# A change to a kernel

A Trainium2 kernel in raw Bass. Each change is traced through the code before it is run; then its result is given, and at the end why.

## The inputs

From the reference program:

~~~python
kernel_name = 'mk_prb_d2_jaxref_r8_49e8df'
~~~

The reference program's inputs, by name, type and shape:

~~~text
L0_attn_x: float32 [16, 256, 128]
L0_attn_Wqkv: float32 [384, 128]
L0_attn_Wout: float32 [128, 128]
L0_ffn_wg: float32 [128, 8]
L0_ffn_W: float32 [8, 128, 128]
L0_ffn_b: float32 [8, 128]
L1_attn_Wqkv: float32 [384, 128]
L1_attn_bqkv: float32 [384]
L1_attn_Wout: float32 [128, 128]
L1_attn_bout: float32 [128]
L1_attn_Wgate: float32 [128, 128]
L1_attn_bgate: float32 [128]
L1_attn_pos_bias: float32 [38, 16]
L1_ffn_gate_w: float32 [128, 8]
L1_ffn_gate_b: float32 [8]
L1_ffn_w1: float32 [8, 128, 512]
L1_ffn_b1: float32 [8, 512]
L1_ffn_w2: float32 [8, 512, 128]
L1_ffn_b2: float32 [8, 128]
L1_ffn_ws1: float32 [128, 512]
L1_ffn_bs1: float32 [512]
L1_ffn_ws2: float32 [512, 128]
L1_ffn_bs2: float32 [128]
~~~

## The kernel

This version passes the check below. Parts that the changes do not touch are left out, as marked.

~~~python
from contextlib import ExitStack
import concourse.bass as bass
from concourse import mybir
F32 = mybir.dt.float32
BF16 = mybir.dt.bfloat16
I32 = mybir.dt.int32
ALU = mybir.AluOpType
ACT = mybir.ActivationFunctionType
AX = mybir.AxisListType
P = 128
B, T, D = 16, 256, 128
H, DK = 16, 8
NT = B * T // P
ST = 4
NS = NT // ST
SC = ST * P
E = 8
# ... lines 18 to 31 left out
LINE = 640
# ... lines 33 to 43 stand in the diff
            return ctx.enter_context(nc.sbuf_tensor(name, shape, dt))
# ... lines 45 to 51 stand in the diff
        flip = sb("flip", [P, P])
# ... lines 53 to 56 left out
        bcol = sb("bcol", [P, E * HC + HC + 3])
# ... lines 58 to 62 left out
        bdiag1 = sb("bdiag1", [4 * E + 1, ST, D])
        upper = sb("upper", [P, P])
        ones_sq = sb("ones_sq", [P, P])
        rank8 = sb("rank8", [P, E])
# ... lines 67 to 78 stand in the diff
        comb_s = sb("comb_s", [P, ST, E])
        combT = sb("combT", [4 * E + 1, P])
        acc = [sb(f"acc{i}", [P, ST, D]) for i in range(2)]
# ... lines 82 to 87 stand in the diff
        brow = egraw[0:E * HC + HC + 3, 0:P]
        eg = [sb(f"eg{u}", [P, T]) for u in range(2)]
# ... lines 90 to 103 left out
        xn = sb("xn", [P, ST, D])
        xnT = sb("xnT", [P, SC])
# ... lines 106 to 114 left out
        wide = [sb(f"wide{q}", [P, 4 * LW]) for q in range(4)]
# ... lines 116 to 118 left out
        psS = [ctx.enter_context(nc.psum_tensor(f"psS{i}", [P, 2, 512], F32)) for i in range(2)]
        psN = [ctx.enter_context(nc.psum_tensor(f"psN{i}", [P, 512], F32)) for i in range(2)]
        psA = ctx.enter_context(nc.psum_tensor("psA", [P, 512], F32))
        psB = ctx.enter_context(nc.psum_tensor("psB", [P, 512], F32))
# ... lines 123 to 125 left out
        newt, xn_done, xn_turned, xnT_done, xnT_kept = sem("newt"), sem("xn_done"), sem("xn_turned"), sem("xnT_done"), sem("xnT_kept")
        q_ps, k_ps, v_ps = sem("q_ps"), sem("k_ps"), sem("v_ps")
        hi_done, rest_done, mid_done, lo_done = sem("hi_done"), sem("rest_done"), sem("mid_done"), sem("lo_done")
        v_out, logits_out, vpad_done = sem("v_out"), sem("logits_out"), sem("vpad_done")
# ... lines 130 to 133 left out
        stored = sem("stored")
        masks_done, ones_done = sem("masks_done"), sem("ones_done")
        late_in, later_in, wt1_ps, wt1_done = sem("late_in"), sem("later_in"), sem("wt1_ps"), sem("wt1_done")
        lines_done, lines_in, tables_in = sem("lines_done"), sem("lines_in"), sem("tables_in")
        pos_in, key_ps, key_done = sem("pos_in"), sem("key_ps"), sem("key_done")
        query_ps, query_done, table_copied = sem("query_ps"), sem("query_done"), sem("table_copied")
        routing, loc_ps, route_exp, comb_done = sem("routing"), sem("loc_ps"), sem("route_exp"), sem("comb_done")
        stat_in, comb_s_done, combT_ps, combT_done = sem("stat_in"), sem("comb_s_done"), sem("combT_ps"), sem("combT_done")
        bias_ps, mix_ps, mixed, x1_kept = sem("bias_ps"), sem("mix_ps"), sem("mixed"), sem("x1_kept")
# ... lines 143 to 155 stand in the diff
            body(base, True, False)
            with engine.Fori(base + 1, base + NS - 1) as s:
                body(s, False, False)
            body(base + NS - 1, False, True)
        def spread_over(t, pattern):
            return bass.AP(tensor=t[:].tensor, offset=t[:].offset, ap=pattern)
        x_tiles = x.rearrange("b (t p) d -> p (b t) d", p=P)
        @block.sync
        def _(sp):
            sp.dma_start(X[:, 0:ST, :], x_tiles[:, 0:ST, :]).then_inc(x_first, 16)
            sp.dma_start(pbT[:], pos_bias.rearrange("o h -> h o"), allow_slow_non_contiguous=True).then_inc(pos_in, 16)
            sp.dma_start(wraw[:, 0:3, :], wqkv0.rearrange("(c p) d -> p c d", p=P)).then_inc(w_in, 16)
# ... lines 168 to 173 stand in the diff
                sp.dma_start(dst, src).then_inc(later_in, 16)
# ... lines 175 to 177 left out
            for i in range(2):
                late(acc[i][:], w_exp0[4 * i:4 * i + 4].rearrange("e f h -> f e h"))
            late(brow[0:E * HC, :], b1.rearrange("e (c p) -> (e c) p", p=P))
# ... lines 181 to 196 stand in the diff
                    for r, i in enumerate(which):
                        sp.dma_start(to[u][DK * r:DK * (r + 1), :, :],
                                     scr[i][:, u * T:(u + 1) * T].rearrange("(h d) t -> d h t", d=DK))\
# ... lines 200 to 203 left out
            by_key = bass.AP(tensor=scr_line.tensor, offset=scr_line.offset + T - (P - 1), ap=[[1, P], [LINE, H], [1, T]])
            sp.dma_start(btab[:, :, P:QW], by_key).then_inc(tables_in, 16)
            by_query = bass.AP(tensor=scr_line.tensor, offset=scr_line.offset + H * LINE + LINE - 2 * T,
# ... lines 207 to 215 stand in the diff
            later(wv1[:, P:P + E], gate_w)
            later(ws1_sb[:], ws1)
            later(ws2_sb[:], ws2.rearrange("(c p) n -> p c n", p=P))
            for t in range(ST):
                later(bdiag0[E * t:E * (t + 1), t, :], b_exp0)
                later(bdiag1[E * t:E * (t + 1), t, :], b2)
                later(bdiag1[4 * E:4 * E + 1, t, :], bs2.rearrange("(a n) -> a n", a=1))
            def body(s, first, last):
# ... lines 224 to 237 stand in the diff
            def load_maxima(u, n):
# ... lines 239 to 249 stand in the diff
            load_maxima(0, 0)
            def body1(s, first, last):
                if not last:
                    sp.wait_ge(mix_ps, E * (s - NS + 1))
# ... lines 254 to 260 stand in the diff
                if not last:
                    load_maxima(0, 2 * (s - NS) + 2)
# ... lines 263 to 279 stand in the diff
            pool.memset(ident[:], 0.0).then_inc(consts, 1)
            pool.memset(diagcap[:], CLIP_HI).then_inc(consts, 1)
            pool.memset(flip[:], 0.0).then_inc(consts, 1)
            pool.memset(ones_sq[:], 1.0).then_inc(consts, 1)
            pool.wait_ge(consts, 4)
            pool.affine_select(out=ident[:], in_=ident[:], compare_op=ALU.not_equal, fill=1.0, base=0,
                               pattern=[[-1, P]], channel_multiplier=1).then_inc(masks_done, 1)
            pool.affine_select(out=upper[:], in_=ones_sq[:], compare_op=ALU.is_gt, fill=0.0, base=0,
                               pattern=[[1, P]], channel_multiplier=-1).then_inc(masks_done, 1)
            pool.affine_select(out=flip[:], in_=flip[:], compare_op=ALU.not_equal, fill=1.0, base=-(P - 1),
                               pattern=[[1, P]], channel_multiplier=1).then_inc(masks_done, 1)
            both = diagcap[:].rearrange("p (a n) -> p a n", a=2)
            pool.affine_select(out=both, in_=both, compare_op=ALU.is_ge, fill=0.0, base=0,
                               pattern=[[0, 2], [1, P]], channel_multiplier=-1).then_inc(masks_done, 1)
# ... lines 294 to 299 stand in the diff
                pool.memset(qs[u][:].bitcast(F32)[0:SROWS], 0.0)
# ... lines 301 to 345 left out
            def body1(s, first, last):
# ... lines 347 to 351 left out
                gates(s + 1, 0, 2 * s + 1)
# ... lines 353 to 358 stand in the diff
                if layer[0]:
                    return x1[:, t, :]
                return X[:, bass.ds(step * ST + t, 1), :].rearrange("p a d -> p (a d)")
            layer = [0]
            def moments_of(step):
                for t in range(ST):
                    dve.bn_stats(stats[:, t, :], tokens(step, t)).then_inc(stat_done, 1)
                dve.wait_ge(stat_done, (step + 1) * ST)
# ... lines 367 to 369 left out
                dve.wait_ge(mom_done, (step + 1) * ST)
                dve.tensor_scalar(var_eps[:], moments[:, :, 1], EPS, None, ALU.add).then_inc(var_done, 1)
            def normalise(step):
                dve.wait_ge(pow_done, step + 1)
                dve.tensor_tensor(newton[:], rstd0[:], rstd0[:], ALU.mult).then_inc(newt, 1)
                dve.wait_ge(newt, 4 * step + 1)
                dve.tensor_tensor(newton[:], newton[:], var_eps[:], ALU.mult).then_inc(newt, 1)
                dve.wait_ge(newt, 4 * step + 2)
                dve.tensor_scalar(newton[:], newton[:], -0.5, 1.5, ALU.mult, ALU.add).then_inc(newt, 1)
# ... lines 379 to 384 stand in the diff
                last.then_inc(xn_done, 1)
            def split(step):
                for n, (w, ps) in enumerate((("q", psA), ("k", psB))):
                    dve.wait_ge(hi_done, 2 * step + n + 1)
                    if layer[0]:
                        dve.scalar_tensor_tensor(out=rest[w][:], in0=ps[:], scalar=bqkg[:, n:n + 1], in1=parts[w][0][:],
                                                 op0=ALU.add, op1=ALU.subtract).then_inc(rest_done, 1)
                    else:
                        dve.tensor_tensor(rest[w][:], ps[:], parts[w][0][:], ALU.subtract).then_inc(rest_done, 1)
# ... lines 394 to 477 left out
            count = [0]
            def link(instruction):
                count[0] += 1
                instruction.then_inc(routing, 1)
                dve.wait_ge(routing, count[0])
            def wide3(t):
                return spread_over(t, [[NT, P], [1, NT], [0, E]])
            def first_of(onehot, top, logits):
                ranks = spread_over(rank8, [[E, P], [0, NT], [1, E]])
                link(dve.tensor_tensor(onehot, logits, wide3(top), ALU.is_equal))
                link(dve.tensor_tensor(onehot, onehot, ranks, ALU.mult))
                link(dve.tensor_reduce(out=rs[3][:], in_=onehot, axis=AX.X, op=ALU.max))
                link(dve.tensor_tensor(onehot, onehot, wide3(rs[3]), ALU.is_equal))
            dve.wait_ge(logits_out, 2 * NS)
# ... lines 492 to 495 left out
            link(dve.tensor_tensor(rt[1], logit0[:], wide3(rs[0]), ALU.subtract))
            dve.wait_ge(route_exp, 1)
            link(dve.tensor_reduce(out=rs[1][:], in_=rt[1], axis=AX.X, op=ALU.add))
# ... lines 499 to 514 stand in the diff
            dve.wait_ge(comb_done, 1)
            layer[0] = 1
            def pick(at):
                dve.tensor_copy(comb_s[:], comb[:, bass.ds(at * ST, ST), :]).then_inc(comb_s_done, 1)
            def experts(at, dst):
# ... lines 520 to 525 left out
                for e in range(E):
                    ps = psA if e % 2 else psB
# ... lines 528 to 555 left out
            def negate(n):
# ... lines 557 to 566 left out
                dve.tensor_tensor(mparts[:, :, 2, :], mrest[:], mparts[:, :, 1, :], ALU.subtract).then_inc(neg_done, 1)
# ... lines 568 to 574 left out
            split(NS)
# ... lines 576 to 581 stand in the diff
                    pick(s - NS + 1)
# ... lines 583 to 586 left out
                    add_out_1(s - NS - 1)
# ... lines 588 to 596 stand in the diff
                    split(s + 1)
# ... lines 598 to 608 left out
            def add_layer1(u, at):
                dve.wait_ge(out_ps, 2 * (at + NS) + u + 1)
                dve.wait_ge(x1_kept, 16 * (at + 1))
                ps = psB if u else psA
                dst = X[:, bass.ds(ST * at + 2 * u, 2), :]
                dve.tensor_tensor(dst, dst, ps[:, 0:2 * D].rearrange("p (t d) -> p t d", t=2), ALU.add).then_inc(x_done, 1)
# ... lines 615 to 617 left out
                add_layer1(1, at)
# ... lines 619 to 665 stand in the diff
            act.activation(wT0[:].rearrange("p c d -> p (c d)"), psA[:], ACT.Copy).then_inc(wt_done, 1)
# ... lines 667 to 744 left out
            def combT_out(n):
                act.wait_ge(combT_ps, n + 1)
                if not (isinstance(n, int) and n == 0):
                    act.wait_ge(bias_ps, n)
                act.activation(combT[0:4 * E, :], psA[0:4 * E, 0:P], ACT.Copy).then_inc(combT_done, 1)
# ... lines 750 to 768 left out
            def body1(s, first, last):
                exps1(s, 0, 0)
# ... lines 771 to 776 stand in the diff
                exps1(s, 0, 3)
# ... lines 778 to 783 left out
                    maxima_out(0, 2 * (s - NS) + 2, s)
# ... lines 785 to 806 stand in the diff
# ... lines 807 to 944 left out
# ... lines 945 to 953 stand in the diff
                if q > 0:
                    pe.wait_ge(biased, n + 8 * u + 2 * q + half - 1)
                elif u == 0 and not first:
                    pe.wait_ge(biased, n + half - 1)
# ... lines 958 to 975 left out
            def turn_maxima(n):
# ... lines 977 to 981 left out
                for qt in range(2):
# ... lines 983 to 991 stand in the diff
            def experts(at):
                bias_and_comb(at, bdiag0)
                pe.wait_ge(stat_in, 16 * (at + 1))
                for e in range(E):
                    ps = psA if e % 2 else psB
                    if e == 1:
                        pe.wait_ge(bias_added, at + 1)
# ... lines 999 to 1029 left out
            def body1(s, first, last):
# ... lines 1031 to 1041 left out
                if not last:
                    if not first:
                        pe.wait_ge(x_done, 2 * s - 1)
# ... lines 1045 to 1050 stand in the diff
                    pe.wait_ge(mixed, E * (at + 2))
# ... lines 1052 to 1079 left out
            steps(pe, body1, NS)
# ... lines 1081 to 1122 stand in the diff
        "L1_ffn_bs2"]
# ... lines 1124 to 1137 left out
~~~

## The check

Each version is built for the chip and then run in the instruction-level simulator with its race detector on. The run must end, and the outputs must be finite and agree with the reference within bounds. A version can fail by a data race, a semaphore race, a deadlock, NaN or inf, wrong values, a read of memory that it has not written, or a refusal by the build. The simulator fills memory that was never written with NaN and refuses most reads of bytes that still belong to an earlier tile.

## Change 1, to the kernel above

~~~diff
--- before.py
+++ after.py
@@ -33,11 +33,17 @@
 HID = 512
 HC = HID // P
 LW = 4 * P
+SLOTS = 2 * P
+BLOCKS = 2 * B * T // SLOTS + E
+FRONT = NS // 2
 def build(nc, x, wqkv0, wout0, wg0, w_exp0, b_exp0, wqkv1, bqkv1, wout1, bout1, wgate1, bgate1, pos_bias,
           gate_w, gate_b, w1, b1, w2, b2, ws1, bs1, ws2, bs2, out):
     scr_q = nc.dram_tensor("scr_q", (3, P, SC), BF16, kind="Internal").ap()
     scr_k = nc.dram_tensor("scr_k", (3, P, SC), BF16, kind="Internal").ap()
     scr_line = nc.dram_tensor("scr_line", (2, H, LINE), F32, kind="Internal").ap()
+    scr_x = nc.dram_tensor("scr_x", (2 * NS, P, SC), F32, kind="Internal").ap()
+    x_slots = nc.dram_tensor("x_slots", (BLOCKS * SLOTS, D), F32, kind="Internal").ap()
+    y_slots = nc.dram_tensor("y_slots", (BLOCKS * SLOTS, D), F32, kind="Internal").ap()
     ctx = ExitStack()
     with ctx:
         def sb(name, shape, dt=F32):
@@ -45,7 +51,7 @@
         def sem(name):
             return ctx.enter_context(nc.semaphore(name))
         X = sb("X", [P, NT, D])
-        XNT = sb("XNT", [P, NT * P])
+        XN = sb("XN", [P, NT, D])
         logit0 = sb("logit0", [P, NT, E])
         ident = sb("ident", [P, P])
         ident16 = sb("ident16", [P, P], BF16)
@@ -67,12 +73,27 @@
         tables = sb("tables", [P, H * QW + H * T])
         btab = tables[:, 0:H * QW].rearrange("p (h c) -> p h c", h=H)
         btabq = tables[:, H * QW:H * (QW + T)].rearrange("p (h c) -> p h c", h=H)
-        w1_sb = tables[:, 0:E * HID].rearrange("p (e n) -> p e n", e=E)
-        w2_sb = tables[:, E * HID:2 * E * HID].rearrange("p (e c n) -> p e c n", e=E, c=HC)
+        at, block_bufs = 0, {}
+        for name, width in (("x", 2 * D), ("w1", HID), ("w2", HC * D), ("xT", SLOTS), ("y", 2 * D), ("b1", HC)):
+            for u in range(2):
+                block_bufs[name, u] = tables[:, at:at + width]
+                at += width
+        picked = tables[:, 0:2 * NT * D].rearrange("p (t k d) -> p t k d", k=2, d=D)
         ws1_sb = sb("ws1_sb", [P, HID])
         ws2_sb = sb("ws2_sb", [P, HC, D])
         pbT = sb("pbT", [H, len(OFFSETS)])
         lines = tables[0:H, 0:2 * LINE].rearrange("h (a c) -> h a c", a=2)
+        slot0 = sb("slot0", [P, E])
+        steps16 = sb("steps16", [P, B * T // SLOTS])
+        numbers = sb("numbers", [P, BLOCKS])
+        many = sb("many", [P, E, B * T // SLOTS])
+        filled = sb("filled", [P, E])
+        n_blocks = sb("n_blocks", [P, E])
+        ends = [sb(f"ends{i}", [P, E]) for i in range(2)]
+        passed = sb("passed", [P, BLOCKS, E])
+        block_e = sb("block_e", [P, BLOCKS])
+        block_at = sb("block_at", [P, BLOCKS], I32)
+        slots_at = sb("slots_at", [P, 2, NT], I32)
         xstat = sb("xstat", [P, SC])
         wraw = xstat[:].rearrange("p (c n) -> p c n", c=4)
         comb = sb("comb", [P, NT, E])
@@ -82,6 +103,7 @@
         x1 = acc[1]
         routes = sb("routes", [P, 3 * NT * E])
         rt = [routes[:, i * NT * E:(i + 1) * NT * E].rearrange("p (t e) -> p t e", e=E) for i in range(3)]
+        rt += [xstat[:, i * NT * E:(i + 1) * NT * E].rearrange("p (t e) -> p t e", e=E) for i in range(2)]
         wraw1 = routes[:, 0:5 * P].rearrange("p (c n) -> p c n", c=5)
         rs = [sb(f"rs{i}", [P, NT]) for i in range(4)]
         egraw = sb("egraw", [P, SC])
@@ -143,13 +165,17 @@
         gate_ps, eg_out, eg_done = sem("gate_ps"), sem("eg_out"), sem("eg_done")
         ranked, maxed, neg_done, negT_ps, negT_done = sem("ranked"), sem("maxed"), sem("neg_done"), sem("negT_ps"), sem("negT_done")
         neg_step, gated, lined, bias_added = sem("neg_step"), sem("gated"), sem("lined"), sem("bias_added")
-        y_banks = [psN[0], psN[1], psB]
-        ONEHOT_AT, SHIFTED_AT, SECOND_AT = 5, 6, 29
+        ONEHOT_AT, SHIFTED_AT, SECOND_AT, BOTH_AT = 5, 6, 30, 29
         WT1 = 6
         LATE, LATER = 9, 18
         m_in = [sem("m_in0"), sem("m_in1")]
         biased, exp1_done = sem("biased"), sem("exp1_done")
-        w_exp_in = [sem(f"w_exp_in{i}") for i in range(4)]
+        xn_kept, both_ps, slots_done, table_done = sem("xn_kept"), sem("both_ps"), sem("slots_done"), sem("table_done")
+        spare_in, slots_in = sem("spare_in"), sem("slots_in")
+        x_in, w2_in, y_stored, picked_in = ([sem(f"{n}{u}") for u in range(2)] for n in ("x_in", "w2_in", "y_stored", "picked_in"))
+        xb_turned, xb_done, b1_done, hidb_ps = sem("xb_turned"), sem("xb_done"), sem("b1_done"), sem("hidb_ps")
+        gelub_done, yb_ps, yb_done, summed = sem("gelub_done"), sem("yb_ps"), sem("yb_done"), sem("summed")
+        first_added = sem("first_added")
         hid_ps, gelu_done, y_ps, y_used = sem("hid_ps"), sem("gelu_done"), sem("y_ps"), sem("y_used")
         block = ctx.enter_context(nc.Block())
         def steps(engine, body, base=0):
@@ -168,6 +194,7 @@
             sp.dma_start(wraw[:, 3, :], wout0).then_inc(w_in, 16)
             sp.dma_start(wv0[:, P:P + E], wg0).then_inc(w_in, 16)
             sp.dma_start(X[:, ST:NT, :], x_tiles[:, ST:NT, :]).then_inc(x_rest, 16)
+            layer = [0]
             def late(dst, src):
                 sp.dma_start(dst, src).then_inc(late_in, 16)
             def later(dst, src):
@@ -181,16 +208,16 @@
             late(brow[E * HC:E * HC + HC, :], bs1.rearrange("(c p) -> c p", p=P))
             late(brow[E * HC + HC:E * HC + HC + 2, :], bqkv1[0:2 * P].rearrange("(c p) -> c p", p=P))
             late(brow[E * HC + HC + 2:E * HC + HC + 3, :], bgate1.rearrange("(c p) -> c p", p=P))
-            def spread(step, at, read=None):
+            def spread(step):
                 sp.wait_ge(hi_done, 2 * (step + 1))
                 sp.wait_ge(mid_done, 2 * (step + 1))
                 sp.wait_ge(lo_done, 2 * (step + 1))
                 for scr, w in ((scr_q, "q"), (scr_k, "k")):
                     for i in range(3):
                         sp.dma_start(scr[i], parts[w][i][:]).then_inc(scratch_in, 16)
-                if read is not None:
-                    sp.wait_ge(stat_in, read)
-                sp.dma_start(XNT[:, bass.ds(at * SC, SC)], xnT[:]).then_inc(xnT_kept, 16)
+                sp.dma_start(scr_x[bass.ds(step, 1)].rearrange("a p n -> (a p) n"), xnT[:]).then_inc(xnT_kept, 16)
+                if layer[0]:
+                    sp.dma_start(XN[:, bass.ds((step - NS) * ST, ST), :], xn[:]).then_inc(xn_kept, 16)
                 sp.wait_ge(scratch_in, 96 * (step + 1))
             def load(u):
                 for scr, to, which in ((scr_q, qs, Q_PARTS), (scr_k, ks, K_PARTS)):
@@ -207,9 +234,11 @@
                                ap=[[1, P], [LINE, H], [1, T]])
             sp.dma_start(btabq, by_query).then_inc(tables_in, 16)
             sp.wait_ge(consts, 7)
-            spread(0, 0)
+            spread(0)
             load(0)
             load(1)
+            sp.dma_start(x_slots.rearrange("(a p) d -> p a d", p=P),
+                         spread_over(ones_sq, [[P, P], [0, BLOCKS * SLOTS // P], [1, D]])).then_inc(spare_in, 16)
             later(bias_v[:, 0:P], bqkv1[2 * P:3 * P].rearrange("(a n) -> a n", a=1))
             later(bias_v[:, P:P + E], gate_b.rearrange("(a n) -> a n", a=1))
             later(bias_o[:], bout1.rearrange("(a n) -> a n", a=1))
@@ -224,14 +253,14 @@
                 if last:
                     return
                 sp.wait_ge(qk_in[1], 192 * (s + 1))
-                spread(s + 1, s + 1)
+                spread(s + 1)
                 sp.wait_ge(scored, 16 * s + 8)
                 load(0)
                 sp.wait_ge(scored, 16 * s + 16)
                 load(1)
             steps(sp, body)
             def fetch(at):
-                sp.dma_start(xstat[:], XNT[:, bass.ds(at * SC, SC)]).then_inc(stat_in, 16)
+                sp.dma_start(xstat[:], scr_x[bass.ds(at, 1)].rearrange("a p n -> (a p) n")).then_inc(stat_in, 16)
             def keep(at):
                 sp.wait_ge(mixed, E * (at + 1))
                 sp.dma_start(X[:, bass.ds(at * ST, ST), :], x1[:]).then_inc(x1_kept, 16)
@@ -239,11 +268,12 @@
                 sp.wait_ge(negT_done, n + 1)
                 for i in range(3):
                     sp.dma_start(qs[u][SROWS + i:SROWS + i + 1, :, :], mT[H * i:H * (i + 1), :]).then_inc(m_in[u], 16)
+            layer[0] = 1
             sp.wait_ge(xnT_kept, 16 * NS)
             fetch(0)
             keep(0)
             sp.wait_ge(qk_in[1], 192 * NS)
-            spread(NS, 0, 16)
+            spread(NS)
             sp.wait_ge(scored, 16 * NS)
             load(0)
             load(1)
@@ -254,7 +284,7 @@
                     fetch(s - NS + 1)
                     keep(s - NS + 1)
                     sp.wait_ge(qk_in[1], 192 * (s + 1))
-                    spread(s + 1, s - NS + 1, 16 * (s - NS + 2))
+                    spread(s + 1)
                     sp.wait_ge(scored, 16 * s + 8)
                     load(0)
                 load_maxima(1, 2 * (s - NS) + 1)
@@ -263,17 +293,46 @@
                     sp.wait_ge(scored, 16 * s + 16)
                     load(1)
             steps(sp, body1, NS)
+            def fetch_shared(step):
+                sp.wait_ge(hid_ps, HC * step)
+                fetch(NS + step)
+            def load_block(j, u):
+                e = sp.value_load(block_at[0:1, bass.ds(j, 1)], min_val=0, max_val=E - 1)
+                if not (isinstance(j, int) and j < 2):
+                    sp.wait_ge(hidb_ps, HC * (j - 1))
+                sp.dma_start(block_bufs["x", u].rearrange("p (a d) -> p a d", a=2),
+                             x_slots[bass.ds(j * SLOTS, SLOTS), :].rearrange("(a p) d -> p a d", p=P)).then_inc(x_in[u], 16)
+                sp.dma_start(block_bufs["w1", u], w1[bass.ds(e, 1)].rearrange("a p n -> (a p) n")).then_inc(x_in[u], 16)
+                if not (isinstance(j, int) and j < 2):
+                    sp.wait_ge(yb_ps, j - 1)
+                sp.dma_start(block_bufs["w2", u].rearrange("p (c n) -> p c n", c=HC),
+                             w2[bass.ds(e, 1)].rearrange("a (c p) n -> p (a c) n", p=P)).then_inc(w2_in[u], 16)
+            def store_block(j, u):
+                sp.wait_ge(yb_done, j + 1)
+                sp.dma_start(y_slots[bass.ds(j * SLOTS, SLOTS), :].rearrange("(a p) d -> p a d", p=P),
+                             block_bufs["y", u].rearrange("p (a d) -> p a d", a=2)).then_inc(y_stored[u], 16)
+            sp.wait_ge(xnT_kept, 32 * NS)
+            sp.wait_ge(table_done, 1)
+            fetch(NS)
+            with sp.Fori(1, FRONT) as s:
+                fetch_shared(s)
             sp.wait_ge(maxed, 16 * NS)
             sp.wait_ge(biased, 16 * NS)
-            for i in range(4):
-                sp.dma_start(w1_sb[:, 2 * i:2 * i + 2, :], w1[2 * i:2 * i + 2].rearrange("e p n -> p e n")).then_inc(w_exp_in[i], 16)
-                for e in (2 * i, 2 * i + 1):
-                    sp.dma_start(w2_sb[:, e, :, :], w2[e].rearrange("(c p) n -> p c n", p=P)).then_inc(w_exp_in[i], 16)
+            sp.wait_ge(slots_in, 32 * NT)
+            load_block(0, 0)
+            load_block(1, 1)
+            with sp.Fori(0, BLOCKS // 2 - 1) as i:
+                for u in range(2):
+                    load_block(2 * i + u + 2, u)
+                    store_block(2 * i + u, u)
+            for u in range(2):
+                store_block(BLOCKS - 2 + u, u)
+            with sp.Fori(FRONT, NS) as s:
+                fetch_shared(s)
             out_tiles = out.rearrange("b (t p) d -> p (b t) d", p=P)
-            def body2(s, first, last):
-                sp.wait_ge(y_used, (E + 1) * (s + 1))
+            with sp.Fori(0, NS) as s:
+                sp.wait_ge(summed, s + 1)
                 sp.dma_start(out_tiles[:, bass.ds(s * ST, ST), :], acc[0][:]).then_inc(stored, 16)
-            steps(sp, body2)
             sp.wait_ge(stored, 16 * NS)
         @block.gpsimd
         def _(pool):
@@ -294,6 +353,9 @@
             pool.wait_ge(masks_done, 1)
             pool.tensor_copy(ident16[:], ident[:]).then_inc(consts, 1)
             pool.memset(minus_half[:], -0.5).then_inc(consts, 1)
+            pool.iota(steps16[:], pattern=[[SLOTS, B * T // SLOTS]], base=0, channel_multiplier=0,
+                      allow_small_or_imprecise_dtypes=True)
+            pool.iota(numbers[:], pattern=[[1, BLOCKS]], base=0, channel_multiplier=0, allow_small_or_imprecise_dtypes=True)
             pool.memset(bdiag0[:], 0.0)
             pool.memset(bdiag1[:], 0.0)
             for u in range(2):
@@ -353,6 +415,23 @@
                 pad(s + 1, 1, 8 * s + 8)
                 gates(s + 1, 1, 2 * s + 2)
             steps(pool, body1, NS)
+            pool.wait_ge(xn_kept, 16 * NS)
+            pool.wait_ge(slots_done, 1)
+            pool.wait_ge(spare_in, 16)
+            for t in range(NT):
+                for k in range(2):
+                    pool.indirect_dma_start(x_slots, bass.IndirectOffsetOnAxis(ap=slots_at[:, k, t:t + 1], axis=0),
+                                            XN[:, t, :], None).then_inc(slots_in, 16)
+            for u in range(2):
+                pool.wait_ge(y_stored[u], 8 * BLOCKS)
+            for t in range(NT):
+                u, before = t // ST % 2, t // (2 * ST)
+                if t % ST == 0 and before:
+                    pool.wait_ge(picked_in[u], 32 * ST * before)
+                for k in range(2):
+                    pool.indirect_dma_start(picked[:, t, k, :], None, y_slots,
+                                            bass.IndirectOffsetOnAxis(ap=slots_at[:, k, t:t + 1], axis=0))\
+                        .then_inc(picked_in[u], 16)
         @block.vector
         def _(dve):
             def tokens(step, t):
@@ -379,6 +458,8 @@
                 dve.wait_ge(newt, 4 * step + 3)
                 dve.tensor_tensor(rstd[:], rstd0[:], newton[:], ALU.mult).then_inc(newt, 1)
                 dve.wait_ge(newt, 4 * step + 4)
+                if layer[0] and not (isinstance(step, int) and step == NS):
+                    dve.wait_ge(xn_kept, 16 * (step - NS))
                 for t in range(ST):
                     last = dve.tensor_scalar(xn[:, t, :], tokens(step, t),
                                              moments[:, t, 0:1], rstd[:, t:t + 1], ALU.subtract, ALU.mult)
@@ -499,16 +580,19 @@
             link(dve.reciprocal(rs[2][:], rs[1][:]))
             finish(1, B - 1)
             add_out(1, B - 1)
-            dve.wait_ge(loc_ps, 1)
+            def places(a, b, n_loc):
+                dve.wait_ge(loc_ps, n_loc)
+                dve.memset(rt[a][:, 0, :], 0.0)
+                link(dve.tensor_copy(rt[a][:, 1:NT, :], totals[:, 0:NT - 1, :]))
+                k = 1
+                while k < NT:
+                    dve.tensor_copy(rt[b][:, 0:k, :], rt[a][:, 0:k, :])
+                    link(dve.tensor_tensor(rt[b][:, k:NT, :], rt[a][:, k:NT, :], rt[a][:, 0:NT - k, :], ALU.add))
+                    a, b, k = b, a, 2 * k
+                link(dve.tensor_tensor(rt[b], psA[:, 0:NT * E].rearrange("p (t e) -> p t e", e=E), rt[a], ALU.add))
+                return a, b
             totals = psB[:, 0:NT * E].rearrange("p (t e) -> p t e", e=E)
-            dve.memset(rt[1][:, 0, :], 0.0)
-            link(dve.tensor_copy(rt[1][:, 1:NT, :], totals[:, 0:NT - 1, :]))
-            a, b, k = 1, 2, 1
-            while k < NT:
-                dve.tensor_copy(rt[b][:, 0:k, :], rt[a][:, 0:k, :])
-                link(dve.tensor_tensor(rt[b][:, k:NT, :], rt[a][:, k:NT, :], rt[a][:, 0:NT - k, :], ALU.add))
-                a, b, k = b, a, 2 * k
-            link(dve.tensor_tensor(rt[b], psA[:, 0:NT * E].rearrange("p (t e) -> p t e", e=E), rt[a], ALU.add))
+            a, b = places(1, 2, 1)
             link(dve.tensor_scalar(rt[b], rt[b], float(CAP), None, ALU.is_lt))
             link(dve.tensor_tensor(rt[b], rt[b], rt[0], ALU.mult))
             dve.tensor_tensor(comb[:], rt[b], wide3(rs[2]), ALU.mult).then_inc(comb_done, 1)
@@ -576,6 +660,51 @@
             for q in range(4):
                 maxima(0, q)
             negate(0)
+            def choose():
+                dve.wait_ge(logits_out, 4 * NS)
+                link(dve.tensor_reduce(out=rs[0][:], in_=logit0[:], axis=AX.X, op=ALU.max))
+                first_of(rt[0], rs[0], logit0[:])
+                link(dve.scalar_tensor_tensor(out=rt[1].rearrange("p t e -> p (t e)"), in0=rt[0].rearrange("p t e -> p (t e)"),
+                                              scalar=-1e38, in1=logit0[:].rearrange("p t e -> p (t e)"), op0=ALU.mult, op1=ALU.add))
+                link(dve.tensor_reduce(out=rs[1][:], in_=rt[1], axis=AX.X, op=ALU.max))
+                first_of(rt[2], rs[1], rt[1])
+                link(dve.tensor_tensor(rt[1], rt[0], rt[2], ALU.add))
+                assert count[0] == BOTH_AT, count[0]
+                link(dve.tensor_tensor(rs[1][:], rs[1][:], rs[0][:], ALU.subtract))
+                assert count[0] == SECOND_AT
+            def weights_and_slots():
+                a, b = places(3, 4, 2)
+                link(dve.tensor_tensor(filled[:], rt[a][:, NT - 1, :], totals[:, NT - 1, :], ALU.add))
+                M = B * T // SLOTS
+                link(dve.tensor_tensor(many[:], spread_over(filled, [[E, P], [1, E], [0, M]]),
+                                       spread_over(steps16, [[M, P], [0, E], [1, M]]), ALU.is_gt))
+                link(dve.tensor_reduce(out=n_blocks[:], in_=many[:], axis=AX.X, op=ALU.add))
+                link(dve.tensor_copy(ends[0][:], n_blocks[:]))
+                c, d, k = 0, 1, 1
+                while k < E:
+                    dve.tensor_copy(ends[d][:, 0:k], ends[c][:, 0:k])
+                    link(dve.tensor_tensor(ends[d][:, k:E], ends[c][:, k:E], ends[c][:, 0:E - k], ALU.add))
+                    c, d, k = d, c, 2 * k
+                link(dve.tensor_tensor(slot0[:], ends[c][:], n_blocks[:], ALU.subtract))
+                link(dve.tensor_scalar(slot0[:], slot0[:], float(SLOTS), None, ALU.mult))
+                link(dve.tensor_tensor(rt[b], rt[b], spread_over(slot0, [[E, P], [0, NT], [1, E]]), ALU.add))
+                for k, (onehot, at) in enumerate(((rt[0], rs[0]), (rt[2], rs[3]))):
+                    link(dve.tensor_tensor(rt[a], rt[b], onehot, ALU.mult))
+                    link(dve.tensor_reduce(out=at[:], in_=rt[a], axis=AX.X, op=ALU.add))
+                    last = dve.tensor_copy(slots_at[:, k, :], at[:])
+                last.then_inc(slots_done, 1)
+                link(dve.tensor_tensor(passed[:], spread_over(numbers, [[BLOCKS, P], [1, BLOCKS], [0, E]]),
+                                       spread_over(ends[c], [[E, P], [0, BLOCKS], [1, E]]), ALU.is_ge))
+                link(dve.tensor_reduce(out=block_e[:], in_=passed[:], axis=AX.X, op=ALU.add))
+                link(dve.tensor_scalar(block_e[:], block_e[:], float(E - 1), None, ALU.min))
+                dve.tensor_copy(block_at[:], block_e[:]).then_inc(table_done, 1)
+                dve.wait_ge(route_exp, 2)
+                link(dve.tensor_scalar(rs[0][:], rs[1][:], 1.0, None, ALU.add))
+                link(dve.reciprocal(rs[2][:], rs[0][:]))
+                link(dve.tensor_tensor(rs[1][:], rs[1][:], rs[2][:], ALU.mult))
+                link(dve.tensor_tensor(rt[0], rt[0], wide3(rs[2]), ALU.mult))
+                link(dve.tensor_tensor(rt[2], rt[2], wide3(rs[1]), ALU.mult))
+                dve.tensor_tensor(comb[:], rt[0], rt[2], ALU.add).then_inc(comb_done, 1)
             def body1(s, first, last):
                 n = 2 * (s - NS)
                 if not last:
@@ -588,9 +717,13 @@
                 if not last:
                     experts(s - NS + 1, x1)
                     moments_of(s + 1)
+                else:
+                    choose()
                 add_bias(s, 0, 2)
                 if not last:
                     normalise(s + 1)
+                else:
+                    weights_and_slots()
                 add_bias(s, 0, 3)
                 maxima(n + 1, 0)
                 if not last:
@@ -619,47 +752,75 @@
             steps(dve, body1, NS)
             finish(1, 2 * B - 1)
             add_out_1(NS - 1)
-            dve.wait_ge(logits_out, 4 * NS)
-            link(dve.tensor_reduce(out=rs[0][:], in_=logit0[:], axis=AX.X, op=ALU.max))
-            first_of(rt[0], rs[0], logit0[:])
-            link(dve.scalar_tensor_tensor(out=rt[1].rearrange("p t e -> p (t e)"), in0=rt[0].rearrange("p t e -> p (t e)"),
-                                          scalar=-1e38, in1=logit0[:].rearrange("p t e -> p (t e)"), op0=ALU.mult, op1=ALU.add))
-            link(dve.tensor_reduce(out=rs[1][:], in_=rt[1], axis=AX.X, op=ALU.max))
-            first_of(rt[2], rs[1], rt[1])
-            link(dve.tensor_tensor(rs[1][:], rs[1][:], rs[0][:], ALU.subtract))
-            assert count[0] == SECOND_AT
-            dve.wait_ge(route_exp, 2)
-            link(dve.tensor_scalar(rs[0][:], rs[1][:], 1.0, None, ALU.add))
-            link(dve.reciprocal(rs[2][:], rs[0][:]))
-            link(dve.tensor_tensor(rs[1][:], rs[1][:], rs[2][:], ALU.mult))
-            link(dve.tensor_tensor(rt[0], rt[0], wide3(rs[2]), ALU.mult))
-            link(dve.tensor_tensor(rt[2], rt[2], wide3(rs[1]), ALU.mult))
-            dve.tensor_tensor(comb[:], rt[0], rt[2], ALU.add).then_inc(comb_done, 1)
-            dve.wait_ge(comb_done, 2)
-            def body2(s, first, last):
-                if not first:
-                    dve.wait_ge(y_used, (E + 1) * s)
+            def shared(s):
+                dve.wait_ge(y_used, s)
                 dve.tensor_copy(comb_s[:], comb[:, bass.ds(s * ST, ST), :]).then_inc(comb_s_done, 1)
+                stream = X[:, bass.ds(s * ST, ST), :]
                 dve.wait_ge(bias_ps, NS + s + 1)
-                if not first:
+                dve.tensor_tensor(stream, psA[:].rearrange("p (t d) -> p t d", t=ST), stream, ALU.add).then_inc(bias_added, 1)
+                dve.wait_ge(bias_added, NS + s + 1)
+                dve.wait_ge(y_ps, s + 1)
+                dve.tensor_tensor(stream, psN[0][:].rearrange("p (t d) -> p t d", t=ST), stream, ALU.add).then_inc(y_used, 1)
+            def take_tokens(j, u):
+                dve.wait_ge(xb_turned, j + 1)
+                dve.tensor_copy(block_bufs["xT", u], (psB if u else psA)[:, 0:SLOTS]).then_inc(xb_done, 1)
+            def take_bias(j, u):
+                e = dve.value_load(block_at[0:1, bass.ds(j, 1)], min_val=0, max_val=E - 1)
+                if not (isinstance(j, int) and j < 2):
+                    dve.wait_ge(gelub_done, HC * (j - 1))
+                dve.tensor_tensor(block_bufs["b1", u], bcol[:, bass.ds(e * HC, HC)], ones_sq[:, 0:HC], ALU.mult).then_inc(b1_done, 1)
+            def take_result(j, u):
+                dve.wait_ge(yb_ps, j + 1)
+                if not (isinstance(j, int) and j < 2):
+                    dve.wait_ge(y_stored[u], 16 * ((j - u) // 2) if isinstance(j, int) else 16 * half_of[0])
+                dve.tensor_copy(block_bufs["y", u], psN[u][:, 0:2 * D]).then_inc(yb_done, 1)
+            with dve.Fori(0, FRONT) as s:
+                shared(s)
+            half_of = [None]
+            for j in range(2):
+                take_bias(j, j)
+            for j in range(2):
+                take_tokens(j, j)
+            for j in range(2):
+                take_tokens(j + 2, j)
+                take_result(j, j)
+                take_bias(j + 2, j)
+            with dve.Fori(1, BLOCKS // 2 - 1) as i:
+                half_of[0] = i
+                for u in range(2):
+                    take_tokens(2 * i + u + 2, u)
+                    take_result(2 * i + u, u)
+                    take_bias(2 * i + u + 2, u)
+            for u in range(2):
+                take_result(BLOCKS - 2 + u, u)
+            def combine(s, pair, u):
+                dve.wait_ge(picked_in[u], 32 * ST * (pair + 1))
+                if not (isinstance(s, int) and s == 0):
                     dve.wait_ge(stored, 16 * s)
-                dve.tensor_tensor(acc[0][:], psA[:].rearrange("p (t d) -> p t d", t=ST), X[:, bass.ds(s * ST, ST), :],
-                                  ALU.add).then_inc(bias_added, 1)
-                dve.wait_ge(bias_added, NS + s + 1)
-                for i in range(E + 1):
-                    y = y_banks[i % 3]
-                    dve.wait_ge(y_ps, (E + 1) * s + i + 1)
-                    if i == 0:
-                        dve.tensor_tensor(acc[0][:], acc[0][:], y[:].rearrange("p (t d) -> p t d", t=ST), ALU.add).then_inc(y_used, 1)
-                        dve.wait_ge(y_used, (E + 1) * s + 1)
-                        continue
-                    if i > 1:
-                        dve.wait_ge(y_used, (E + 1) * s + i)
+                for k in range(2):
                     for t in range(ST):
-                        last_one = dve.scalar_tensor_tensor(out=acc[0][:, t, :], in0=y[:, t * D:(t + 1) * D],
-                                                            scalar=comb_s[:, t, i - 1:i], in1=acc[0][:, t, :], op0=ALU.mult, op1=ALU.add)
-                    last_one.then_inc(y_used, 1)
-            steps(dve, body2)
+                        if k == 0:
+                            before = X[:, bass.ds(s * ST + t, 1), :].rearrange("p a d -> p (a d)")
+                        else:
+                            before = acc[0][:, t, :]
+                        done = dve.scalar_tensor_tensor(out=acc[0][:, t, :],
+                                                        in0=picked[:, bass.ds(s * ST + t, 1), k, :].rearrange("p a d -> p (a d)"),
+                                                        scalar=rs[2 - k][:, bass.ds(s * ST + t, 1)], in1=before,
+                                                        op0=ALU.mult, op1=ALU.add)
+                    done.then_inc(summed if k else first_added, 1)
+                    if k == 0:
+                        dve.wait_ge(first_added, s + 1)
+            dve.wait_ge(y_used, FRONT)
+            for s in range(2):
+                shared(FRONT + s)
+                combine(s, 0, s)
+            with dve.Fori(1, NS // 4) as i:
+                for u in range(2):
+                    shared(FRONT + 2 * i + u)
+                    combine(2 * i + u, i, u)
+            with dve.Fori(NS // 4, NS // 2) as i:
+                for u in range(2):
+                    combine(2 * i + u, i, u)
         @block.scalar
         def _(act):
             act.wait_ge(wt_ps, 1)
@@ -771,6 +932,9 @@
                 exps1(s, 0, 1)
                 if not last:
                     combT_out(s - NS + 1)
+                else:
+                    act.wait_ge(routing, SECOND_AT)
+                    act.activation(rs[1][:], rs[1][:], ACT.Exp).then_inc(route_exp, 1)
                 exps1(s, 0, 2)
                 if not last:
                     turn(s + 1, False)
@@ -785,22 +949,30 @@
                 for q in range(4):
                     exps1(s, 1, q)
             steps(act, body1, NS)
-            act.wait_ge(routing, SECOND_AT)
-            act.activation(rs[1][:], rs[1][:], ACT.Exp).then_inc(route_exp, 1)
-            def body2(s, first, last):
-                for i in range(E + 1):
-                    n = (E + 1) * s + i
-                    h = wide[i % 3][:].rearrange("p (c n) -> p c n", c=HC)
-                    at = E * HC if i == 0 else HC * (i - 1)
-                    for c in range(HC):
-                        act.wait_ge(hid_ps, HC * n + c + 1)
-                        if c == 0 and not (first and i < 3):
-                            act.wait_ge(y_ps, n - 2)
-                        act.activation(h[:, c, :], psS[c // 2][:, c % 2, :], ACT.Gelu, bias=bcol[:, at + c:at + c + 1])\
-                            .then_inc(gelu_done, 1)
-                    if i == 1:
-                        combT_out(NS + s)
-            steps(act, body2)
+            def shared(s):
+                combT_out(NS + s)
+                act.wait_ge(y_ps, s)
+                for c in range(HC):
+                    act.wait_ge(hid_ps, HC * s + c + 1)
+                    act.activation(wide[2][:, c * SC:(c + 1) * SC], psS[c // 2][:, c % 2, :], ACT.Gelu,
+                                   bias=bcol[:, E * HC + c:E * HC + c + 1]).then_inc(gelu_done, 1)
+            def blocks(j, u):
+                act.wait_ge(b1_done, j + 1)
+                if not (isinstance(j, int) and j < 2):
+                    act.wait_ge(yb_ps, j - 1)
+                for c in range(HC):
+                    act.wait_ge(hidb_ps, HC * j + 2 * (c // 2) + 2)
+                    act.activation(wide[u][:, c * SLOTS:(c + 1) * SLOTS], psS[u][:, c // 2, c % 2 * SLOTS:(c % 2 + 1) * SLOTS],
+                                   ACT.Gelu, bias=block_bufs["b1", u][:, c:c + 1]).then_inc(gelub_done, 1)
+            with act.Fori(0, FRONT) as s:
+                shared(s)
+            for j in range(2):
+                blocks(j, j)
+            with act.Fori(1, BLOCKS // 2) as i:
+                for u in range(2):
+                    blocks(2 * i + u, u)
+            with act.Fori(FRONT, NS) as s:
+                shared(s)
         @block.tensor
         def _(pe):
             pe.wait_ge(masks_done, 4)
@@ -945,9 +1117,11 @@
             out_project(1, B - 1)
             pe.wait_ge(routing, ONEHOT_AT)
             pe.wait_ge(x_done, B)
-            flat = rt[0].rearrange("p t e -> p (t e)")
-            pe.matmul(psA[:, 0:NT * E], upper[:], flat, start=True, stop=True)
-            pe.matmul(psB[:, 0:NT * E], ones_sq[:], flat, start=True, stop=True).then_inc(loc_ps, 1)
+            def count_tokens(chosen):
+                flat = chosen.rearrange("p t e -> p (t e)")
+                pe.matmul(psA[:, 0:NT * E], upper[:], flat, start=True, stop=True)
+                pe.matmul(psB[:, 0:NT * E], ones_sq[:], flat, start=True, stop=True).then_inc(loc_ps, 1)
+            count_tokens(rt[0])
             layer[0] = 1
             def bank_free1(s, u, q, half, first):
                 n = 16 * (s - NS)
@@ -983,9 +1157,12 @@
                     last = pe.matmul(psB[0:3 * H, qt * P:(qt + 1) * P],
                                      mparts[:, qt, :, :].rearrange("p a h -> p (a h)"), ident16[:], start=True, stop=True)
                 last.then_inc(negT_ps, 1)
-            def bias_and_comb(n, w):
+            def bias_and_comb(n, w=None):
                 pe.wait_ge(comb_s_done, n + 1)
                 pe.transpose(psA[0:4 * E, 0:P], comb_s[:].rearrange("p t e -> p (t e)"), ident[:]).then_inc(combT_ps, 1)
+                if w is not None:
+                    bias_product(n, w)
+            def bias_product(n, w):
                 pe.wait_ge(combT_done, n + 1)
                 rows = 4 * E + (w is bdiag1)
                 pe.matmul(psA[:], combT[0:rows, :], w[:].rearrange("k t d -> k (t d)"), start=True, stop=True).then_inc(bias_ps, 1)
@@ -1045,6 +1222,9 @@
                     else:
                         pe.wait_ge(negT_done, 1)
                     experts(at + 1)
+                else:
+                    pe.wait_ge(routing, BOTH_AT)
+                    count_tokens(rt[1])
                 score(s, 0, 2, first)
                 weigh(s, 0, 0, False)
                 if not last:
@@ -1081,42 +1261,67 @@
             weigh(2 * NS - 1, 1, 2, False)
             weigh(2 * NS - 1, 1, 3, False)
             out_project(1, 2 * B - 1)
-            def hidden(s, i, first):
-                n = (E + 1) * s + i
-                if first and i >= 1 and i % 2:
-                    pe.wait_ge(w_exp_in[i // 2], 48)
+            def shared(s):
+                bias_and_comb(NS + s)
+                pe.wait_ge(stat_in, 16 * (NS + s + 1))
+                pe.wait_ge(gelu_done, HC * s)
                 for c in range(HC):
-                    if not (first and i == 0):
-                        pe.wait_ge(gelu_done, HC * n + c - HC + 1)
-                    else:
-                        pe.wait_ge(biased, 16 * NS)
-                    w = ws1_sb[:, c * P:(c + 1) * P] if i == 0 else w1_sb[:, i - 1, c * P:(c + 1) * P]
-                    pe.matmul(psS[c // 2][:, c % 2, :], w, XNT[:, bass.ds(s * SC, SC)], start=True, stop=True).then_inc(hid_ps, 1)
-            def outputs(s, i, first):
-                n = (E + 1) * s + i
-                h = wide[i % 3][:].rearrange("p (c n) -> p c n", c=HC)
-                if not (first and i < 3):
-                    pe.wait_ge(y_used, n - 2)
-                pe.wait_ge(gelu_done, HC * (n + 1))
+                    pe.matmul(psS[c // 2][:, c % 2, :], ws1_sb[:, c * P:(c + 1) * P], xstat[:], start=True, stop=True).then_inc(hid_ps, 1)
+                bias_product(NS + s, bdiag1)
+                pe.wait_ge(gelu_done, HC * (s + 1))
+                pe.wait_ge(y_used, s)
                 for t in range(ST):
                     for c in range(HC):
-                        w = ws2_sb[:, c, :] if i == 0 else w2_sb[:, i - 1, c, :]
-                        last = pe.matmul(y_banks[i % 3][:, t * D:(t + 1) * D], h[:, c, t * P:(t + 1) * P], w,
-                                         start=(c == 0), stop=(c == HC - 1))
+                        last = pe.matmul(psN[0][:, t * D:(t + 1) * D], wide[2][:, c * SC + t * P:c * SC + (t + 1) * P],
+                                         ws2_sb[:, c, :], start=(c == 0), stop=(c == HC - 1))
                 last.then_inc(y_ps, 1)
-            pe.wait_ge(xnT_kept, 32 * NS)
+            def turn_block(j, u, pair):
+                pe.wait_ge(x_in[u], 32 * (pair + 1))
+                ps = psB if u else psA
+                for t in range(2):
+                    last = pe.transpose(ps[:, t * P:(t + 1) * P], block_bufs["x", u][:, t * D:(t + 1) * D], ident[:])
+                last.then_inc(xb_turned, 1)
+            def hidden(j, u):
+                pe.wait_ge(xb_done, j + 1)
+                for c in range(HC):
+                    pe.matmul(psS[u][:, c // 2, c % 2 * SLOTS:(c % 2 + 1) * SLOTS], block_bufs["w1", u][:, c * P:(c + 1) * P],
+                              block_bufs["xT", u], start=True, stop=True).then_inc(hidb_ps, 1)
+            def results(j, u, pair):
+                pe.wait_ge(w2_in[u], 16 * (pair + 1))
+                pe.wait_ge(gelub_done, HC * (j + 1))
+                if not (isinstance(j, int) and j < 2):
+                    pe.wait_ge(yb_done, j - 1)
+                for t in range(2):
+                    for c in range(HC):
+                        last = pe.matmul(psN[u][:, t * D:(t + 1) * D], wide[u][:, c * SLOTS + t * P:c * SLOTS + (t + 1) * P],
+                                         block_bufs["w2", u][:, c * D:(c + 1) * D], start=(c == 0), stop=(c == HC - 1))
+                last.then_inc(yb_ps, 1)
             pe.wait_ge(heads_done, 2 * B)
             pe.wait_ge(x_done, 2 * B)
-            def body2(s, first, last):
-                hidden(s, 0, first)
-                for i in range(1, E + 1):
-                    hidden(s, i, first)
-                    outputs(s, i - 1, first)
-                    if i == 1:
-                        pe.wait_ge(bias_added, NS + s)
-                        bias_and_comb(NS + s, bdiag1)
-                outputs(s, E, first)
-            steps(pe, body2)
+            pe.wait_ge(biased, 16 * NS)
+            shared(0)
+            with pe.Fori(1, FRONT) as s:
+                shared(s)
+            pe.wait_ge(y_used, FRONT)
+            pe.wait_ge(bias_added, NS + FRONT)
+            turn_block(0, 0, 0)
+            turn_block(1, 1, 0)
+            hidden(0, 0)
+            for j in range(2):
+                hidden(j + 1, 1 - j)
+                turn_block(j + 2, j, 1)
+                results(j, j, 0)
+            with pe.Fori(1, BLOCKS // 2 - 1) as i:
+                for u in range(2):
+                    hidden(2 * i + u + 1, 1 - u)
+                    turn_block(2 * i + u + 2, u, i + 1)
+                    results(2 * i + u, u, i)
+            hidden(BLOCKS - 1, 1)
+            results(BLOCKS - 2, 0, BLOCKS // 2 - 1)
+            results(BLOCKS - 1, 1, BLOCKS // 2 - 1)
+            pe.wait_ge(yb_done, BLOCKS)
+            with pe.Fori(FRONT, NS) as s:
+                shared(s)
 _INS = ["L0_attn_x", "L0_attn_Wqkv", "L0_attn_Wout", "L0_ffn_wg", "L0_ffn_W", "L0_ffn_b", "L1_attn_Wqkv", "L1_attn_bqkv",
         "L1_attn_Wout", "L1_attn_bout", "L1_attn_Wgate", "L1_attn_bgate", "L1_attn_pos_bias", "L1_ffn_gate_w",
         "L1_ffn_gate_b", "L1_ffn_w1", "L1_ffn_b1", "L1_ffn_w2", "L1_ffn_b2", "L1_ffn_ws1", "L1_ffn_bs1", "L1_ffn_ws2",
~~~

### Trace

1. Hunks in order.
- Constants: SLOTS=256, BLOCKS=2·4096/256+8=40, FRONT=4. New DRAM `scr_x`, `x_slots`, `y_slots`.
- `XNT` becomes `XN`, both 16 KiB per partition.
- `tables` is re-cut into `block_bufs` and `picked`. Small routing tiles are added, and `rt[3]`, `rt[4]` alias `xstat`.
- Semaphores: `w_exp_in` goes. `xn_kept`, `slots_in`, `x_in`, `y_stored`, `picked_in`, `summed` and others come.
- SP: `spread` writes `scr_x` and `XN`, a ones fill goes to `x_slots`, and `fetch` reads `scr_x`. New `fetch_shared`, `load_block`, `store_block` and a final store loop.
- Pool: two iotas, scatters into `x_slots`, gathers from `y_slots`.
- DVE: `normalise` waits for `xn_kept`; `places`, `choose`, `weights_and_slots`, `shared`, block steps and `combine`.
- ACT: the second Exp moves into the last `body1`; `shared` and `blocks`.
- PE: `count_tokens`, split `bias_product`, `shared`, `turn_block`, `hidden`, `results`.

2. Sizes. `tables` is read up to H·(QW+T) columns, and `by_key` fills QW−P=T columns, so QW=384 and the tile has 10240 columns. `block_bufs` takes 2·(256+512+512+256+256+4)=3592 columns and `picked` takes 8192. Both fit. The new small tiles add under 3 KiB. The total cannot be formed from the printed lines.

3. Link counts. The old `SECOND_AT` was 29 with 12 links in the second routing, so 17 precede it. `places` has 1+5+1=7 links, as the inlined code had. `choose` adds 1+4+1+1+4+1=12, which gives 29=`BOTH_AT`, then one more for 30=`SECOND_AT`. Both asserts hold.

4. Does `count_tokens(rt[1])` overwrite PSUM that is still in use? DVE runs `add_out_1(s - NS - 1)` just before `choose()`, so both banks have been read before routing reaches 29. The later `turn_maxima` into psB follows DVE's `negate`, which is issued after `weights_and_slots`. `places` reads psA and psB inside that function, so this closes.

5. Does the last `body1` hang? DVE waits `loc_ps` 2, and PE raises it before `score(s, 0, 2)`. DVE's preceding `add_bias(s, 0, 2)` needs that score, so PE is already past the count. `route_exp` 2 needs ACT past `exps1(s, 0, 1)` and routing 30, both earlier. No cycle appears here in the printed lines.

6. Slot arithmetic. `upper` is 1 where column > row, so psA counts earlier tokens in the tile. After five swaps `rt[4]` is the exclusive prefix over tiles and `rt[3]` the position. `filled` is the total, and `many` counts m with filled > 256m, which is the ceiling. The block total stays below 40. Each token has its own position within its expert's blocks, and the two choices of a token are different experts, so indices are unique, which the Trainium skill's DMA page asks of a scatter.

7. `xstat` aliases `rt[3]` and `rt[4]`, exactly 2·256=512 columns. PE's last layer-1 read is `experts(NS-1)` one step earlier. SP refills it with `fetch(NS)` only after `table_done`, which DVE raises after the last use of `rt[a]`. Closed.

8. Block pipeline. `load_block(j)` waits `hidb_ps` 4(j−1) for x and w1 and `yb_ps` j−1 for w2, so blocks up to j−2 are finished. For j=4: PE `hidden(3)`, `turn_block(4)`, `results(2)`. The load of x for 4 itself waits for `hidden(2)`, already issued, and stands on SP behind `load_block(3)` and `store_block(1)`, which need `results(1)`, also earlier. `hidden(j)` rewrites psS[u] after `results(j-2)` waited for its gelu. ACT waits `2 * (c // 2) + 2`, so both products in a bank are complete before it reads that bank. For j=39, `results` waits `x_in`'s companion `w2_in[1]` at 16·20=320, and 20 loads supply it. Closed.

9. Gathers. Pool waits `y_stored[u]` 8·40=320, which is 20 stores of 16 each. After that every `block_bufs` reader has finished through the yb chain, so `picked` may overwrite them. Each gather group of four tiles raises `picked_in[u]` by 128, and `combine` waits 32·4·(pair+1)=128 for pair 0. Closed.

10. First half of `shared`, s=0..3. SP runs `fetch(NS)` and then `fetch_shared(1..3)` with `hid_ps` waits 4, 8, 12. PE waits `stat_in` 16·(8+s+1). DVE makes `comb_s` after `y_used` s. ACT copies `combT`, then does the gelus. No store is involved, and this advances.

11. Second half. The SP order is: `with sp.Fori(FRONT, NS) as s: fetch_shared(s)` to its end, and only then the loop with `sp.wait_ge(summed, s + 1)` and the DMA that increments `stored`. Can DVE reach all of `shared(4..7)` without `stored`? The DVE order is shared(4), combine(0,0,0), shared(5), combine(1,0,1), then the Fori with shared(6) and so on.

12. Values. `combine(0)` skips the `stored` wait, since s is the int 0. It raises `summed` to 1. `combine(1)` executes `dve.wait_ge(stored, 16 * s)`, that is 16. The only increment of `stored` is in SP's last loop.

13. Where is SP? `fetch_shared(4)` waits `hid_ps` 16, met by the first four. `fetch_shared(5)` waits 20, met by PE `shared(4)`. `fetch_shared(6)` waits 24, met by PE `shared(5)`, whose `comb_s` DVE made before `combine(1)`. `fetch_shared(7)` waits 28, which needs the four `hid_ps` increments of PE `shared(6)`.

14. PE `shared(6)` begins with `bias_and_comb(NS + 6)`, hence `pe.wait_ge(comb_s_done, n + 1)` with n=14: 15. Layer 1 supplied 8 from `pick`, and DVE `shared(0..5)` brings 14. The fifteenth comes from DVE `shared(6)`, which stands after `combine(1)`. Could another engine raise `comb_s_done` or `stored`? `comb_s_done` comes only from `pick` and `shared`, and `stored` only from SP. The cycle is SP (`hid_ps` 28) → PE (`comb_s_done` 15) → DVE (`stored` 16) → SP. It does not depend on data or timing.

15. Remaining places. `comb` is now read without the old `comb_done` 2 wait. DVE meanwhile waits on results that PE and ACT derive from later DVE work, so the write has completed. The dropped `w_exp_in` waits are replaced by `x_in` and `w2_in`. The pointer scalar `rs[2 - k][:, bass.ds(...)]` has a register offset in the Fori; the Trainium skill does not say whether that is refused, and nothing printed shows a fault.

16. Weighing. Routing, slots and block waits close. The only fault found is the cycle in steps 11 to 14, certain on every schedule: the output store of step 0 is queued behind a fetch that needs work DVE will only issue after that store. The forecast is a hang, with SP, PE and DVE stopped in the second half of the shared expert.

Verdict before the run: it deadlocks (chance of passing: 4 in 100).

### Result

The version deadlocked.

~~~text
DeadlockException: Deadlock detected!
simulate(): machine quiescent with 15 timeline(s) still parked — deadlock:
  Core 0: DVE waits for SP, SP waits for PE, PE waits for DVE.
  The program has branches, so an instruction said to be still to come may never run.
  Core 0: DVE is stuck at I-2934 (TensorScalarPtr, kernel.py:806): stored (Sem136) is 0 and mus
~~~

## Trying a fix

Steps 11 to 14 found it. The cut message has DVE (I-2934, line 806) parked with `stored` at 0, and DVE→SP→PE→DVE is their cycle. `store 0` must precede `fetch_shared(7)`; interleaving SP's fetches and stores in DVE's order supplies that and keeps the `acc[0]` guard.

~~~diff
--- before.py
+++ after.py
@@ -328,10 +328,13 @@
             for u in range(2):
                 store_block(BLOCKS - 2 + u, u)
-            with sp.Fori(FRONT, NS) as s:
-                fetch_shared(s)
             out_tiles = out.rearrange("b (t p) d -> p (b t) d", p=P)
-            with sp.Fori(0, NS) as s:
+            def store_out(s):
                 sp.wait_ge(summed, s + 1)
                 sp.dma_start(out_tiles[:, bass.ds(s * ST, ST), :], acc[0][:]).then_inc(stored, 16)
+            with sp.Fori(0, NS - FRONT) as s:
+                fetch_shared(s + FRONT)
+                store_out(s)
+            with sp.Fori(NS - FRONT, NS) as s:
+                store_out(s)
             sp.wait_ge(stored, 16 * NS)
         @block.gpsimd
~~~

SP now issues fetch 4+s and then store s for s from 0 to 3, as DVE runs `shared` and `combine`; stores 4 to 7 follow. Fetch 7 waits `hid_ps` 28 only after stores 0 to 2 are issued, so `stored` reaches 16 and the cycle opens. All counts keep their totals. The remaining risk is a race or wrong value in the combine phase, which the hang hid; the printed waits appear to cover it. Chance of passing: 80 in 100.

The patched version passed the check.

The run confirms that interleaving opens the cycle and that no second fault stops the kernel on this check; the patched version was not run on a chip. The patch cures the fault and keeps every wait. It gives up a lead: `fetch_shared(5)` to `fetch_shared(7)` each now stand behind the preceding store's `summed` wait. Issuing the next fetch just before each store would be another place to mend.

## Why change 1 failed

The rule comes from the code: each engine meets its waits in program order, so a store queued behind a fetch also waits for all that the fetch needs. Before the change, `hidden` read the resident `XNT` and SP's `body2` only stored, so no fetch stood ahead of a store there. A chip would hang too (not run); the Trainium skill's page on debugging hangs lists an unsatisfiable set of semaphore waits as a cause.

The trace in hindsight. Steps 11 to 14 decided it, and they hold: the SP order and the three waits recount correctly. The eight `pick` increments of step 14 rest partly on left-out lines, since only `pick(s - NS + 1)` is printed. Steps 4 and 5 also lean on partly hidden bodies. The patched version leaves routing, block pipeline, gathers and the register-offset scalar of step 15 unchanged, so its pass settles those doubts for the simulator and the build only.

To carry over. When loads that wait on compute and stores that free a buffer share one engine's program, unroll that order against the consumer's: a fetch loop placed wholly before the store loop hangs if any of its fetches needs work queued behind a wait for one of those stores.
